# A change to a kernel

A Trainium2 kernel in Tile. Each change is traced through the code before it is run; then its result is given, and at the end why.

## The inputs

From the reference program:

~~~python
kernel_name = 'mk_seq_preln_d2_jaxref_r8_fac3f7'
~~~

The reference program's inputs, by name, type and shape:

~~~text
L0_attn_x: float32 [4, 1024, 128]
L0_attn_wq: float32 [128, 128]
L0_attn_bq: float32 [128]
L0_attn_wk: float32 [128, 128]
L0_attn_bk: float32 [128]
L0_attn_wv: float32 [128, 128]
L0_attn_bv: float32 [128]
L0_attn_wo: float32 [128, 128]
L0_attn_bo: float32 [128]
L0_attn_gamma: float32 [128]
L0_attn_beta: float32 [128]
L0_ffn_w1_w: float32 [512, 128]
L0_ffn_w1_s: float32 [512]
L0_ffn_w2_w: float32 [512, 128]
L0_ffn_w2_s: float32 [512]
L0_ffn_h1_w: float32 [512, 512]
L0_ffn_h1_s: float32 [512]
L0_ffn_h2_w: float32 [512, 512]
L0_ffn_h2_s: float32 [512]
L0_ffn_w3_w: float32 [128, 512]
L0_ffn_w3_s: float32 [128]
L1_attn_Wq: float32 [128, 128]
L1_attn_Wk: float32 [128, 128]
L1_attn_Wv: float32 [128, 128]
L1_attn_Wg: float32 [128, 128]
L1_attn_Wgk1: float32 [128, 16]
L1_attn_Wgk2: float32 [16, 128]
L1_attn_bgk2: float32 [128]
L1_attn_g_norm_w: float32 [16]
L1_attn_Wo: float32 [128, 128]
L1_ffn_W1: float32 [128, 32]
L1_ffn_b1: float32 [32]
L1_ffn_W2: float32 [32, 8]
L1_ffn_b2: float32 [8]
L1_ffn_Wa: float32 [8, 128, 512]
L1_ffn_Wb: float32 [8, 512, 128]
~~~

## The kernel

This version passes the check below. Parts that the changes do not touch are left out, as marked.

~~~python
import math
from collections import deque
from contextlib import ExitStack
import concourse.bass as bass
import concourse.tile as tile
from concourse import mybir
from concourse.masks import make_identity
F32 = mybir.dt.float32
F32R = mybir.dt.float32r
I32 = mybir.dt.int32
AF = mybir.ActivationFunctionType
ALU = mybir.AluOpType
AX = mybir.AxisListType
PSUM = bass.MemoryType.PSUM
P = 128
B, S, E = 4, 1024, 128
NT = B * S // P
TPB = S // P
EPS = 1e-5
class Block:
    def __init__(self, ctx: ExitStack, tc: tile.TileContext, ins, out):
        self.tc, self.nc, self.ins, self.out = tc, tc.nc, ins, out
        nc = self.nc
# ... lines 24 to 38 stand in the diff
        self.nc.sync.dma_start(t, src.partition_broadcast(P))
        return t
    def load(self, src, name):
        t = self.ctile(list(src.shape), name)
        self.nc.sync.dma_start(t, src)
        return t
    def load_later_weights(self):
        nc, ins = self.nc, self.ins
        self.ffn0_w, self.ffn0_s = {}, {}
        for name in ("w1", "w2", "h1", "h2", "w3"):
            w = ins[f"L0_ffn_{name}_w"]
            self.ffn0_w[name] = t = self.ctile([P, w.shape[0] // P, w.shape[1]], f"{name}_nat")
            nc.sync.dma_start(t, w.rearrange("(c p) i -> p c i", p=P))
            with nc.allow_non_contiguous_dma(reason="at most 512 words"):
                self.ffn0_s[name] = self.load(
                    ins[f"L0_ffn_{name}_s"].rearrange("(c p) -> p c", p=P), f"{name}_s"
# ... lines 55 to 59 left out
        self.first_x = [
            [self.ctile([P, 512], f"first{blk}_{h}", F32R) for h in ("hi", "lo")]
            for blk in range(2)
        ]
        self.half_s, self.both_s = self.ctile([P, 4], "half_s"), self.ctile([P, 4], "both_s")
        nc.vector.tensor_scalar(self.half_s, self.ffn0_s["w1"], 0.5, None, ALU.mult)
        nc.vector.tensor_tensor(self.both_s, self.half_s, self.ffn0_s["w2"], ALU.mult)
# ... lines 67 to 69 left out
        self.gla_w = {
            name: self.load(ins[f"L1_attn_{name}"], f"g{name}")
# ... lines 72 to 74 left out
        wo = ins["L1_attn_Wo"].rearrange("(h j) e -> j h e", h=heads)
        self.gla_w["Wo_nat"] = self.load(ins["L1_attn_Wo"], "gWo_nat")
        self.gla_w["Wo"] = t = self.ctile([P, E], "gWo")
        for j in range(wo.shape[0]):
            nc.sync.dma_start(t[j * heads : (j + 1) * heads, :], wo[j])
        self.gla_w["bgk2"] = self.load(ins["L1_attn_bgk2"].unsqueeze(1), "gbgk2")
        self.gla_w["g_norm_w"] = self.row_bcast(ins["L1_attn_g_norm_w"], "gg_norm_w")
        self.mild = self.ctile([1, 1], "mild", I32)
        self.moe_w = {
            "W1": self.load(ins["L1_ffn_W1"], "mW1"),
            "b1": self.load(ins["L1_ffn_b1"].unsqueeze(1), "mb1"),
            "W2": self.load(ins["L1_ffn_W2"], "mW2"),
            "b2": self.row_bcast(ins["L1_ffn_b2"], "mb2"),
        }
    def compare_pieces(self, work):
        nc = self.nc
        def piece(src):
            r = work.tile([P, 512], F32R, name="rounded", tag="hi")
            eq = work.tile([P, 512], F32, name="eq", tag="raw")
            nc.gpsimd.tensor_copy(r, src)
            nc.gpsimd.tensor_tensor(eq, src, r.bitcast(F32), ALU.subtract)
            nc.gpsimd.tensor_scalar(eq, eq, 0.0, None, ALU.is_equal)
            nc.gpsimd.tensor_tensor(self.same, self.same, eq, ALU.mult)
        out = []
        for nat in self.ffn0_w.values():
            flat = nat.rearrange("p c i -> p (c i)")
            for c in range(0, flat.shape[1], 512):
                out.append(lambda c=c, flat=flat: piece(flat[:, c : c + 512]))
        return out
    def turn_pieces(self, bank):
        nc = self.nc
        def piece(k, nat, dst, ic):
            ps = bank()
            oc_n = nat.shape[1]
            for oc in range(oc_n):
                nc.tensor.transpose(
                    ps[:, oc * P : (oc + 1) * P], nat[:, oc, ic * P : (ic + 1) * P], self.ident
                )
            copy = nc.scalar.copy if k % 2 else nc.vector.tensor_copy
            copy(dst[:, ic, :], ps[:, : oc_n * P])
        out = []
        for name, nat in self.ffn0_w.items():
            for ic in range(nat.shape[2] // P):
                out.append(
# ... lines 119 to 142 stand in the diff
        nc.tensor.matmul(ps[0:1, :], self.mhalf[:, 0:1], self.same, start=True, stop=True)
        top = work.tile([1, 1], F32, name="top", tag="top")
        nc.vector.tensor_reduce(top, ps[0:1, :], AX.X, ALU.max)
        nc.vector.tensor_scalar(self.flag, top, -0.5 * P, None, ALU.is_equal)
    def norm_stats(self, pool, src, n):
        nc = self.nc
        st = pool.tile([P, n, 6], F32, name="ln_st", tag=f"ln_st{n}")
        mv = pool.tile([P, n, 2], F32, name="ln_mv", tag=f"ln_mv{n}")
        rs = pool.tile([P, n], F32, name="ln_rs", tag=f"ln_rs{n}")
        for i in range(n):
            nc.vector.bn_stats(st[:, i, :], src[:, i, :])
        for i in range(n):
            nc.vector.bn_aggr(mv[:, i, :], st[:, i, :])
# ... lines 156 to 161 stand in the diff
        )
    def attention(self):
        tc, nc, ins, xs, ident = self.tc, self.nc, self.ins, self.xs, self.ident
        NC, D, T = 16, 8, 64
        NSET = 2
        NT2 = 4
        KH = 512
        scale = 1.0 / math.sqrt(D)
        with ExitStack() as ctx:
            cp = ctx.enter_context(tc.tile_pool(name="a_const", bufs=1))
            batchp = ctx.enter_context(tc.tile_pool(name="a_batch", bufs=2))
            work = ctx.enter_context(tc.tile_pool(name="a_work", bufs=2))
            expp = ctx.enter_context(tc.tile_pool(name="a_exp", bufs=5))
            ps_big = ctx.enter_context(tc.tile_pool(name="a_psb", bufs=3, space=PSUM))
            ps_acc = ctx.enter_context(tc.tile_pool(name="a_psa", bufs=1, space=PSUM))
# ... lines 177 to 195 stand in the diff
                nc.vector.tensor_reduce(
                    take[key],
                    ident.rearrange("p (g h m) -> p g h m", h=2, m=m)[:, :, 1, :],
                    AX.XY,
                    ALU.add,
                )
                nc.vector.tensor_scalar(sign[key], take[key], -2.0, 1.0, ALU.mult, ALU.add)
            ones = ct([P, P], "a_ones", F32R)
            nc.vector.tensor_scalar(ones, ident, 0.0, 1.0, ALU.mult, ALU.add)
            wv = ct([P, 8, 2, D], "wv")
            nc.sync.dma_start(
                wv, ins["L0_attn_wv"].rearrange("i (h l d) -> i h l d", l=2, d=D)
            )
            wo = ct([P, E], "wo")
            nc.sync.dma_start(wo, ins["L0_attn_wo"])
# ... lines 211 to 222 stand in the diff
            for t in vaug:
                nc.gpsimd.memset(t, 1.0)
            for t in mxpad:
                nc.gpsimd.memset(t, 0.0)
            def misc():
                return ps_misc.tile([P, 512], F32, name="misc", tag="misc")
            def prepare(hf):
                bt = {}
                for key in ("q", "k"):
                    bt[key] = batchp.tile([P, NSET, NC, T], F32R, name=f"{key}{hf}", tag=key)
                bt["v"] = vaug[hf % 2]
                bt["xnb"] = batchp.tile([P, NT2, E], F32, name=f"xnb{hf}", tag="xnb")
                xn = batchp.tile([P, NT2, E], F32, name=f"xn{hf}", tag="xn", bufs=1)
# ... lines 236 to 246 stand in the diff
                def turn():
                    ps = misc()
# ... lines 249 to 260 stand in the diff
                                wpad[key][:, c0 + cc, :],
                                xj[:, j],
# ... lines 263 to 283 stand in the diff
                    ps = misc()
                    ps3 = ps.rearrange("p (g n) -> p g n", g=8)
                    for g in range(8):
                        for cl in range(2):
                            nc.tensor.matmul(
                                ps3[cl * T : (cl + 1) * T, g, :],
                                xnT[:, g * T : (g + 1) * T],
                                wv[:, :, cl, :],
                                start=True,
                                stop=True,
                            )
                    nc.vector.tensor_tensor(
                        bt["v"][:, :, :, 0:D],
                        ps3.rearrange("p g (c d) -> p g c d", d=D),
# ... lines 298 to 308 stand in the diff
                qf = bt["q"][:, i].rearrange("p c t -> p (c t)")
                kf = bt["k"][:, i].rearrange("p c t -> p (c t)")
                nm = work.tile([P, 2, 8, 4], F32, name="nm", tag="nm")
                def step(n, jp):
                    ch, kh = n // 2, n % 2
                    need = {("wk", c) for c in range(0, NC, 4)} | {("wq", 2 * ch // 4 * 4)}
                    while not need <= bt["done"]:
                        ahead.popleft()[1]()
                    ps = ps_big.tile([P, 2, KH], F32, name="mx", tag="big")
                    for jj in range(2):
                        j = 2 * jp + jj
                        nc.tensor.matmul(
                            ps[:, jj, :],
                            qf[32 * j : 32 * j + 32, ch * P : (ch + 1) * P],
                            kf[32 * j : 32 * j + 32, kh * KH : (kh + 1) * KH],
# ... lines 324 to 326 left out
                    nc.vector.tensor_reduce(
                        nm[:, kh, ch, 2 * jp : 2 * jp + 2], ps, AX.X, ALU.max, negate=True
                    )
                def place(h):
                    mp = mxpad[h]
                    def turn():
                        ps = misc()
                        for c in range(4):
                            nc.tensor.transpose(ps[:, c * P : (c + 1) * P], mp[:, c, :], ident)
                        nc.scalar.copy(mT[:, h * KH : (h + 1) * KH], ps)
                    sl = slice(4 * h, 4 * h + 4)
                    least = work.tile([P, 4, 4], F32, name="least", tag="least")
                    nc.vector.tensor_tensor(least, nm[:, 0, sl, :], nm[:, 1, sl, :], ALU.min)
                    hi = work.tile([P, 4, 4], F32R, name="mhi", tag="mhi")
                    nc.vector.tensor_copy(hi, least)
                    mp4 = mp.rearrange("p c (j r) -> p c j r", r=32)
                    nc.gpsimd.tensor_copy(mp4[:, :, :, 0], hi.bitcast(F32))
                    nc.gpsimd.tensor_tensor(
                        mp4[:, :, :, 1], least, hi.bitcast(F32), ALU.subtract
                    )
                    after.append((1, turn))
                for n in range(16):
                    for jp in (1, 0):
                        step(n, jp)
                        yield
                    if n % 8 == 7:
                        after.append((0, lambda h=n // 8: place(h)))
            def finish(hf, i, qh, oacc, ctok, xnb):
                got = {}
                def evacuate():
                    got["o"] = work.tile([P, KH], F32, name="o", tag="o", bufs=1)
                    nc.scalar.copy(got["o"], oacc)
                def normalize():
                    ps = misc()
                    for c in range(4):
# ... lines 362 to 380 stand in the diff
                        nc.tensor.transpose(ps[:, h * P : (h + 1) * P], ctok[:, h, :], ident)
                    ctxT = work.tile([P, 2 * P], F32, name="ctxT", tag="ctxT")
                    nc.scalar.copy(ctxT, ps[:, : 2 * P])
                    got["cT"] = ctxT
                def output():
                    ps = misc()
                    for h in range(2):
                        nc.tensor.matmul(
                            ps[:, h * E : (h + 1) * E],
                            got["cT"][:, h * P : (h + 1) * P],
                            wo,
                            start=True,
                            stop=True,
                        )
                    y = work.tile([P, 2, E], F32, name="y", tag="y")
                    nc.vector.tensor_tensor(
                        y,
                        ps[:, : 2 * E].rearrange("p (h e) -> p h e", h=2),
# ... lines 399 to 422 stand in the diff
                        pend["oacc"][32 * j : 32 * j + 32, :],
                        pend["v"][:, j, pend["ch"], :],
                        pend["p"][j // 2][:, j % 2, :],
                        start=pend["ch"] == 0,
                        stop=pend["ch"] == 7,
# ... lines 428 to 430 left out
            n_half = NT // NT2
            sets = [(hf, i) for hf in range(n_half) for i in range(NSET)]
            after = deque()
            ahead = deque()
            mTs = {}
            halves = {}
            compare = []
            LEAD = 10
            def all_maxima():
# ... lines 440 to 446 stand in the diff
            manual.__enter__()
            for _ in range(LEAD):
                for jp in range(2):
# ... lines 450 to 464 stand in the diff
                if i == 0 and hf + 1 < n_half:
                    halves[hf + 1], todo = prepare(hf + 1)
                    ahead.extend(todo)
# ... lines 468 to 478 stand in the diff
                for qh in range(2):
                    oacc = ps_acc.tile([P, KH], F32, name="oacc", tag="oacc")
                    for ch in range(8):
                        mT = mTs[s]
                        pt = []
                        for jp in range(2):
                            ps = ps_big.tile([P, 2, KH], F32, name="sc", tag="big")
                            for jj in range(2):
                                rows = slice(32 * (2 * jp + jj), 32 * (2 * jp + jj) + 32)
                                nc.tensor.matmul(
                                    ps[:, jj, :],
                                    kf[rows, ch * P : (ch + 1) * P],
                                    qf[rows, qh * KH : (qh + 1) * KH],
# ... lines 492 to 494 left out
                            for jj in range(2):
                                rows = slice(32 * (2 * jp + jj), 32 * (2 * jp + jj) + 32)
                                nc.tensor.matmul(
                                    ps[:, jj, :],
                                    ones[rows, :],
                                    mT[rows, qh * KH : (qh + 1) * KH],
                                    start=False,
                                    stop=True,
                                )
                            pr = expp.tile([P, 2, KH], F32, name="pr", tag="pr")
                            nc.scalar.activation(pr, ps, AF.Exp, scale=scale)
                            pt.append(pr)
                            next(follow, None)
                            if jp:
                                if pend:
                                    weighted(pend)
                            else:
                                others()
                        pend = dict(
                            oacc=oacc, v=cur["v"][:, 4 * i : 4 * i + 4], ch=ch, p=pt,
                            finish=(lambda a=(hf, i, qh, oacc, ctok, cur["xnb"]): finish(*a))
                            if ch == 7 else None,
                        )
# ... lines 518 to 526 stand in the diff
        xn = keep
        if xn is None:
            xn = pool.tile([P, n, E], F32, name=f"{tag}n", tag=f"{tag}n")
        out = pool.tile([P, n * P], F32, name=f"{tag}T", tag=f"{tag}T")
        for h in range(0, n, 4):
            ps = ps_pool.tile([P, 512], F32, name=f"{tag}ps", tag="turn")
            for k in range(4):
                self.norm_apply(xn[:, h + k, :], src[:, h + k, :], mv, rs, h + k)
                nc.tensor.transpose(ps[:, k * P : (k + 1) * P], xn[:, h + k, :], self.ident)
            nc.vector.tensor_copy(out[:, h * P : (h + 4) * P], ps)
        return out
    def ffn0(self, behind):
        tc, nc, xs, ident = self.tc, self.nc, self.xs, self.ident
        FC, TB = 4, 512
        w_nat = self.ffn0_w
        with ExitStack() as ctx:
            cp = ctx.enter_context(tc.tile_pool(name="f_const", bufs=1))
            work = ctx.enter_context(tc.tile_pool(name="f_work", bufs=2))
# ... lines 545 to 547 left out
            for name in ("w1", "w2", "h1", "h2", "w3"):
                nat = w_nat[name]
                oc_n, ic_n = nat.shape[1], nat.shape[2] // P
                t = cp.tile([P, ic_n, oc_n * P], F32, name=f"{name}T", tag=f"{name}T")
                for ic in range(ic_n):
                    ps = ps_t.tile([P, 512], F32, name="wps", tag="turn")
                    for oc in range(oc_n):
                        nc.tensor.transpose(
                            ps[:, oc * P : (oc + 1) * P], nat[:, oc, ic * P : (ic + 1) * P], ident
# ... lines 557 to 560 left out
            def linear(name, src, oc):
                ps = ps_m.tile([P, TB], F32, name="mm", tag="mm")
                n = wT[name].shape[1]
                for ic in range(n):
                    nc.tensor.matmul(
                        ps,
                        wT[name][:, ic, oc * P : (oc + 1) * P],
                        src[:, ic, :],
# ... lines 569 to 575 left out
            turned = self.turned_norm(work, ps_t, xs[:, 0:4, :], "f", 4)
            for blk in range(n_blocks):
                xT = turned.unsqueeze(1)
                h = work.tile([P, FC, TB], F32, name="h", tag="h")
                for oc in range(FC):
# ... lines 581 to 583 left out
                    nc.scalar.activation(sg, gate, AF.Silu, scale=col("w1", oc))
                    nc.vector.scalar_tensor_tensor(
                        h[:, oc, :], val, col("w2", oc), sg, ALU.mult, ALU.mult
                    )
                if blk + 1 < n_blocks:
                    n1 = 4 * (blk + 1)
# ... lines 590 to 602 left out
    def ffn0_rounded(self, behind):
        tc, nc, xs, ident = self.tc, self.nc, self.xs, self.ident
# ... lines 605 to 607 left out
        with ExitStack() as ctx:
            work = ctx.enter_context(tc.tile_pool(name="r_work", bufs=2))
# ... lines 610 to 622 left out
            def bank():
                return ps_m.tile([P, TB], F32, name="mm", tag="mm")
            def products(name, out, src, ic, n_ic):
                for h, half in enumerate(src):
                    for oc, ps in out.items():
                        nc.tensor.matmul(
                            ps,
                            wT[name][:, ic, oc * P : (oc + 1) * P],
                            half,
                            start=ic == 0 and h == 0,
                            stop=ic == n_ic - 1 and h == 1,
                        )
            def norm(blk):
                src = xs[:, 4 * blk : 4 * blk + 4, :]
                got = {}
                def stats():
                    got["ln"] = self.norm_stats(work, src, 4)
                def apply():
                    got["xn"] = xn = work.tile([P, 4, E], F32, name="xn", tag="xn", bufs=1)
                    for k in range(4):
                        self.norm_apply(xn[:, k, :], src[:, k, :], *got["ln"], k)
                def turn():
                    x2 = halves("x", 2)
                    ps = ps_t.tile([P, TB], F32, name="tps", tag="turn")
                    for k in range(4):
                        nc.tensor.transpose(ps[:, k * P : (k + 1) * P], got["xn"][:, k, :], ident)
                    nc.scalar.copy(x2[0], ps)
                    nc.vector.tensor_tensor(x2[1], ps, x2[0].bitcast(F32), ALU.subtract)
                    return x2
                return stats, apply, turn
# ... lines 653 to 716 left out
            for blk in range(n_blocks):
                h, h_next, gp = h_next, None, [nothing] * 5
                x2 = []
# ... lines 720 to 748 left out
    def add_turned(self, ps_pool, yT, n0):
        nc = self.nc
        ps = ps_pool.tile([P, 512], F32, name="yps", tag="turn")
        for k in range(4):
            nc.tensor.transpose(ps[:, k * P : (k + 1) * P], yT[:, k * P : (k + 1) * P], self.ident)
        xt = self.xs[:, n0 : n0 + 4, :]
        nc.vector.tensor_tensor(xt, ps.rearrange("p (k e) -> p k e", k=4), xt, ALU.add)
    def gla(self):
        tc, nc, xs, ident = self.tc, self.nc, self.xs, self.ident
        H, HK, HV, GLR, HB = 8, 16, 16, 16, 512
        NH = S // HB
        with ExitStack() as ctx:
            cp = ctx.enter_context(tc.tile_pool(name="g_const", bufs=1))
            batchp = ctx.enter_context(tc.tile_pool(name="g_batch", bufs=2))
            work = ctx.enter_context(tc.tile_pool(name="g_work", bufs=2))
# ... lines 764 to 766 left out
            def ct(shape, name):
                return cp.tile(shape, F32, name=name, tag=name)
            nat = self.gla_w
# ... lines 770 to 800 left out
            def bank(name):
                return ps_t.tile([P, HB], F32, name=name, tag="turn")
            def prepare(b):
                n0 = b * TPB
# ... lines 805 to 832 left out
            for b in range(B):
                xT, qT, kT, dec = cur
                acc = [ps_o.tile([P, HB], F32, name=f"acc{hb}", tag=f"acc{hb}") for hb in range(NH)]
                def gather(a, qhs):
                    for hb in range(NH):
                        for jq in range(4):
                            nc.tensor.matmul(
                                acc[hb][32 * jq : 32 * jq + 32, :],
                                sel[:, a].rearrange("p a h -> p (a h)"),
                                qhs[jq][:, hb * HB : (hb + 1) * HB],
                                start=a == 0,
                                stop=a == 3,
                            )
                pend = None
                for a in range(4):
                    qhs = []
                    for jq in range(4):
# ... lines 850 to 864 left out
                        qh = work.tile([P, S], F32, name="qh", tag="qh", bufs=8)
# ... lines 866 to 884 left out
                for hb in range(NH):
# ... lines 886 to 906 left out
                    n0 = b * TPB + 4 * hb
                    xt = xs[:, n0 : n0 + 4, :]
# ... lines 909 to 921 left out
    def gla_decay(self, blk, pool, ps_pool):
        nc, GLR, HB = self.nc, 16, 512
        nat = self.gla_w
# ... lines 925 to 928 left out
        src = self.xs[:, 4 * blk : 4 * blk + 4, :]
        got = {}
        def stats():
            got["ln"] = self.norm_stats(pool, src, 4)
        def apply():
            got["xn"] = xn = pool.tile([P, 4, E], F32, name="dn", tag="dn")
            for k in range(4):
                self.norm_apply(xn[:, k, :], src[:, k, :], *got["ln"], k)
        def turn():
            ps = ps_pool.tile([P, HB], F32, name="dps", tag="turn")
            for k in range(4):
                nc.tensor.transpose(ps[:, k * P : (k + 1) * P], got["xn"][:, k, :], self.ident)
            nc.scalar.copy(xT, ps)
        def rank():
            ps = ps_pool.tile([P, HB], F32, name="lps", tag="turn")
            nc.tensor.matmul(ps[:GLR], nat["Wgk1"], xT, start=True, stop=True)
            got["lr"] = lr = pool.tile([GLR, HB], F32, name="lr", tag="lr")
            nc.scalar.copy(lr, ps[:GLR])
        def logs():
            ps = ps_pool.tile([P, HB], F32, name="zps", tag="turn")
            nc.tensor.matmul(ps, nat["Wgk2"], got["lr"], start=True, stop=True)
            got["low"] = low = pool.tile([P, HB], F32, name="low", tag="low")
            got["dec"] = dec = pool.tile([P, HB], F32, name="dec", tag="dec")
# ... lines 952 to 969 left out
        ps = ps_pool.tile([P, 512], F32, name="fps", tag="turn")
# ... lines 971 to 980 left out
    def gla_chunked(self, beside):
        tc, nc, xs, ident = self.tc, self.nc, self.xs, self.ident
        H, HK, HV, HB, C = 8, 16, 16, 512, self.C
        NH, PC = S // HB, HB // C
        with ExitStack() as ctx:
            cp = ctx.enter_context(tc.tile_pool(name="c_const", bufs=1))
            batchp = ctx.enter_context(tc.tile_pool(name="c_batch", bufs=2))
            work = ctx.enter_context(tc.tile_pool(name="c_work", bufs=2))
# ... lines 989 to 991 left out
            def ct(shape, name):
                return cp.tile(shape, F32, name=name, tag=name)
            nat = self.gla_w
# ... lines 995 to 1024 left out
            def bank(name):
                return ps_t.tile([P, HB], F32, name=name, tag="turn")
# ... lines 1027 to 1070 left out
            def scores(un, m):
                res = []
                for half in range(2):
                    ps = ps_a.tile([P, 2, 2, 2, C], F32, name="att", tag="att")
                    for cc in range(2):
                        ch = 2 * m + cc
                        for h in range(2):
                            rows = slice(32 * (2 * half + h), 32 * (2 * half + h) + 32)
# ... lines 1079 to 1097 left out
            for u in range(NH * B):
# ... lines 1099 to 1103 left out
                for c in range(PC):
# ... lines 1105 to 1113 left out
                    last = hb == NH - 1 and c == PC - 1
# ... lines 1115 to 1145 left out
                            add = work.tile([P, P], F32, name="add", tag="add")
# ... lines 1147 to 1177 left out
                n0 = b * TPB + 4 * hb
                xt = xs[:, n0 : n0 + 4, :]
# ... lines 1180 to 1183 left out
    def moe(self, within=None):
        tc, nc, ins, xs = self.tc, self.nc, self.ins, self.xs
        Z, K, RH, FF, FC, TB = 8, 3, 32, 512, 4, 512
        with ExitStack() as ctx:
            cp = ctx.enter_context(tc.tile_pool(name="m_const", bufs=1))
            batchp = ctx.enter_context(tc.tile_pool(name="m_batch", bufs=2))
            small = ctx.enter_context(tc.tile_pool(name="m_small", bufs=2))
            def ct(shape, name, dtype=F32):
                return cp.tile(shape, dtype, name=name, tag=name)
# ... lines 1193 to 1209 left out
            def route(b, xT, ps_t):
# ... lines 1211 to 1224 left out
                pr = small.tile([P, Z], F32, name="pr", tag="pr")
# ... lines 1226 to 1256 left out
                at = small.tile([P, K], F32, name="at", tag="at")
# ... lines 1258 to 1262 left out
                for k in range(K):
                    wa = batchp.tile([P, FF], F32, name=f"wa{k}", tag=f"wa{k}")
                    wb = batchp.tile([P, FC * E], F32, name=f"wb{k}", tag=f"wb{k}")
                    for t, src in ((wa, wa_rows), (wb, wb_rows)):
                        nc.gpsimd.indirect_dma_start(
                            out=t,
                            out_offset=None,
                            in_=src,
                            in_offset=bass.IndirectOffsetOnAxis(ap=at_i[:, k : k + 1], axis=0),
                        )
                    nc.vector.tensor_scalar(wb, wb, wt[:, k : k + 1], None, ALU.mult)
                    zones.append((wa.rearrange("d (p c) -> d c p", c=FC), wb))
                return zones
            def prepare(b, ps_t):
                x_b = xs[:, b * TPB : (b + 1) * TPB, :]
                xn = batchp.tile([P, TPB, E], F32, name="xn", tag="xn")
                xT = self.turned_norm(batchp, ps_t, x_b, "m", TPB, keep=xn)
                zones = route(b, xT, ps_t)
                nc.gpsimd.tensor_tensor(x_b, x_b, xn, ALU.add)
                return xT, zones
            dst = self.out.rearrange("b s e -> (b s) e").rearrange("(n p) e -> p n e", p=P)
            got = []
            if within:
                within(lambda banks: got.append(prepare(0, banks)))
            work = ctx.enter_context(tc.tile_pool(name="m_work", bufs=2))
# ... lines 1288 to 1290 left out
            cur = got[0] if got else prepare(0, ps_t)
            for b in range(B):
                xT, zones = cur
                for hb in range(S // TB):
# ... lines 1295 to 1297 left out
                    def down():
                        n, g = pend.pop(0)
                        k, fc = steps[n]
                        nc.tensor.matmul(
                            zT,
                            zones[k][1][:, fc * E : (fc + 1) * E],
# ... lines 1304 to 1307 left out
                    for n, (k, fc) in enumerate(steps):
# ... lines 1309 to 1318 left out
                        pend.append((n, g))
# ... lines 1320 to 1323 left out
                    while pend:
                        down()
                    zS = work.tile([P, TB], F32, name="zS", tag="zS")
                    nc.vector.tensor_copy(zS, zT)
                    n0 = b * TPB + 4 * hb
                    self.add_turned(ps_t, zS, n0)
                    nc.sync.dma_start(dst[:, n0 : n0 + 4, :], xs[:, n0 : n0 + 4, :])
# ... lines 1331 to 1337 stand in the diff
            result = "it is the result of a comparison: 0 or 1"
            rounded = tc.nc.values_load(k.flag, skip_runtime_bounds_check_because=result)
            with tc.If(rounded > 0) as cmp:
                k.with_decays(k.ffn0_rounded)
            with cmp.Else():
                k.with_decays(k.ffn0)
# ... lines 1344 to 1349 left out
_INS = [
    "L0_attn_x", "L0_attn_wq", "L0_attn_bq", "L0_attn_wk", "L0_attn_bk", "L0_attn_wv",
# ... lines 1352 to 1358 left out
def kernel(**inputs):
# ... lines 1360 to 1370 left out
    out = nc.dram_tensor("out_0", (B, S, E), F32, kind="ExternalOutput").ap()
# ... lines 1372 to 1375 left out
~~~

## The check

Each version is built for the chip and then run in the instruction-level simulator with its race detector on. The run must end, and the outputs must be finite and agree with the reference within bounds. A version can fail by a data race, a semaphore race, a deadlock, NaN or inf, wrong values, a read of memory that it has not written, or a refusal by the build. The simulator fills memory that was never written with NaN and refuses most reads of bytes that still belong to an earlier tile. Tile gives a tile its slot at its first write; tiles of one tag take their slots in the order in which the code first writes them, while other ready work may be reordered; a deadlock over slots is found when the kernel is built. The race detector takes semaphore waits and drains, with what follows from them, as order. Queue order serves between TensorE's matmuls and transposes, except in the row-tile case below; on another engine it does not order a compute instruction's write after an earlier compute instruction's read, whatever the distance. It also counts as data races, when nothing orders them, two engines on one PSUM bank and 32-partition quadrant, reads included; two matmuls from different row tiles of one tiling mode into one bank and quadrant; and two Pool instructions in which different Q7 cores both read or both write the same 16 partitions, the cores being counted from each operand's start partition. A wait on an engine's compute instruction covers its earlier compute instructions. Most reads of SBUF or PSUM bytes last written under another tensor's name are refused, padding included.

## Change 1, to the kernel above

~~~diff
--- before.py
+++ after.py
@@ -24,15 +24,16 @@
         self.const = ctx.enter_context(tc.tile_pool(name="const", bufs=1))
         self.xs = self.ctile([P, NT, E], "xs")
         self.ident = self.ctile([P, P], "ident")
+        self.load_x(ins["L0_attn_x"], 0, 1)
         make_identity(nc, self.ident)
         self.mhalf = self.ctile([P, 16], "mhalf")
         nc.gpsimd.memset(self.mhalf, -0.5)
     def ctile(self, shape, name, dtype=F32):
         return self.const.tile(shape, dtype, name=name, tag=name)
-    def load_x(self, x):
+    def load_x(self, x, first, last):
         src = x.rearrange("b s e -> (b s) e").rearrange("(n p) e -> p n e", p=P)
         h = TPB // 2
-        for n in range(0, NT, h):
+        for n in range(first * h, last * h, h):
             self.nc.sync.dma_start(self.xs[:, n : n + h, :], src[:, n : n + h, :])
     def row_bcast(self, src, name):
         t = self.ctile([P, src.shape[0]], name)
@@ -119,24 +120,21 @@
                     lambda k=len(out), nat=nat, dst=self.ffn0_r[name], ic=ic: piece(k, nat, dst, ic)
                 )
         return out
-    def first_pieces(self, work, bank):
-        nc, out = self.nc, []
+    def first_pieces(self, work, keep, bank):
+        nc, out, turns = self.nc, [], []
         for blk, x2 in enumerate(self.first_x):
             src = self.xs[:, 4 * blk : 4 * blk + 4, :]
-            got = {}
-            def norm(src=src, got=got):
-                mv, rs = self.norm_stats(work, src, 4)
-                got["xn"] = xn = work.tile([P, 4, E], F32, name="xn", tag="raw")
-                for k in range(4):
-                    self.norm_apply(xn[:, k, :], src[:, k, :], mv, rs, k)
-            def turn(x2=x2, got=got):
+            xn = keep.tile([P, 4, E], F32, name=f"first_xn{blk}", tag=f"first_xn{blk}")
+            stats, gather, apply = self.norm_pieces(work, src, 4, xn)
+            def turn(x2=x2, xn=xn):
                 ps = bank()
                 for k in range(4):
-                    nc.tensor.transpose(ps[:, k * P : (k + 1) * P], got["xn"][:, k, :], self.ident)
+                    nc.tensor.transpose(ps[:, k * P : (k + 1) * P], xn[:, k, :], self.ident)
                 nc.scalar.copy(x2[0], ps)
                 nc.vector.tensor_tensor(x2[1], ps, x2[0].bitcast(F32), ALU.subtract)
-            out += [(0, norm), (1, turn)]
-        return out[0::2] + out[1::2]
+            out += [(0, f, 1) for f in stats] + [(0, gather, 1), (0, apply, 2)]
+            turns.append((1, turn, 1))
+        return out + turns
     def set_flag(self, work, bank):
         nc = self.nc
         ps = bank()
@@ -156,6 +154,26 @@
         nc.vector.tensor_scalar(rs, mv[:, :, 1], EPS, None, ALU.add)
         nc.gpsimd.tensor_tensor(rs, rs, self.mhalf[:, :n], ALU.pow)
         return mv, rs
+    def norm_pieces(self, pool, src, n, dst):
+        nc = self.nc
+        st = pool.tile([P, n, 6], F32, name="lp_st", tag=f"ln_st{n}")
+        mv = pool.tile([P, n, 2], F32, name="lp_mv", tag=f"ln_mv{n}")
+        rs = pool.tile([P, n], F32, name="lp_rs", tag=f"ln_rs{n}")
+        def stats(i):
+            for k in (i, i + 1):
+                nc.vector.bn_stats(st[:, k, :], src[:, k, :])
+        def gather():
+            for i in range(n):
+                nc.vector.bn_aggr(mv[:, i, :], st[:, i, :])
+            nc.vector.tensor_scalar(rs, mv[:, :, 1], EPS, None, ALU.add)
+            nc.gpsimd.tensor_tensor(rs, rs, self.mhalf[:, :n], ALU.pow)
+        def apply():
+            for i in range(n):
+                nc.gpsimd.tensor_scalar(
+                    dst[:, i, :], src[:, i, :], mv[:, i, 0:1], rs[:, i : i + 1],
+                    ALU.subtract, ALU.mult,
+                )
+        return [lambda i=i: stats(i) for i in range(0, n, 2)], gather, apply
     def norm_apply(self, dst, src, mv, rs, i):
         self.nc.vector.tensor_scalar(
             dst, src, mv[:, i, 0:1], rs[:, i : i + 1], ALU.subtract, ALU.mult
@@ -177,19 +195,31 @@
             ps_misc = ctx.enter_context(tc.tile_pool(name="a_psm", bufs=1, space=PSUM))
             def ct(shape, name, dtype=F32):
                 return cp.tile(shape, dtype, name=name, tag=name)
-            wpad = {}
-            for key in ("wq", "wk"):
-                nat = ct([P, NC, D], f"{key}_nat")
+            wpad, b4 = {}, {}
+            nats, rows = {}, {}
+            for key, bkey in (("wk", "bk"), ("wq", "bq")):
+                nats[key] = nat = ct([P, NC, D], f"{key}_nat")
                 nc.sync.dma_start(nat, ins[f"L0_attn_{key}"].rearrange("i (c d) -> i c d", d=D))
+                rows[key] = ct([NC, D], f"{bkey}_row")
+                nc.sync.dma_start(
+                    rows[key], ins[f"L0_attn_{bkey}"].rearrange("(c d) -> c d", d=D)
+                )
+            for key in ("wk", "wq"):
                 wp = ct([P, NC, 4, D], f"{key}_pad")
-                nc.vector.tensor_copy(wp, nat.unsqueeze(2).to_broadcast([P, NC, 4, D]))
+                nc.vector.tensor_copy(wp, nats[key].unsqueeze(2).to_broadcast([P, NC, 4, D]))
                 wpad[key] = wp.rearrange("p c r d -> p c (r d)")
-            b4 = {"wq": ct([P, NC], "bq4"), "wk": ct([P, NC], "bk4")}
-            for key, bkey in (("wq", "bq"), ("wk", "bk")):
-                src = ins[f"L0_attn_{bkey}"].rearrange("(c d) -> d c", d=D)
-                with nc.allow_non_contiguous_dma(reason="128 words"):
-                    for j in range(16):
-                        nc.scalar.dma_start(b4[key][D * j : D * j + D, :], src)
+                wide = ct([NC, 16, D], f"{key}_wide")
+                nc.vector.tensor_copy(wide, rows[key].unsqueeze(1).to_broadcast([NC, 16, D]))
+                ps = ps_misc.tile([P, 512], F32, name="b4ps", tag="misc")
+                nc.tensor.matmul(
+                    ps[:, :NC],
+                    wide.rearrange("c j d -> c (j d)"),
+                    ident[:NC, :NC],
+                    start=True,
+                    stop=True,
+                )
+                b4[key] = ct([P, NC], f"{key}_b4")
+                nc.vector.tensor_copy(b4[key], ps[:, :NC])
             take, sign = {}, {}
             for key, m in (("wq", D), ("wk", 2 * D)):
                 take[key], sign[key] = ct([P, 1], f"{key}_take"), ct([P, 1], f"{key}_sign")
@@ -211,12 +241,13 @@
             bvb = ct([P, 8, D], "bvb")
             bsrc = ins["L0_attn_bv"].rearrange("(h l d) -> l h d", l=2, d=D)
             for cl in range(2):
-                nc.scalar.dma_start(
+                nc.sync.dma_start(
                     bvb[cl * T : (cl + 1) * T], bsrc[cl].partition_broadcast(T)
                 )
             bo_b, gamma_b, beta_b = (
                 self.row_bcast(ins[f"L0_attn_{k}"], f"{k}_b") for k in ("bo", "gamma", "beta")
             )
+            self.load_x(ins["L0_attn_x"], 1, NT // NT2)
             self.load_later_weights()
             vaug = [ct([P, 8, 8, 32], f"vaug{i}") for i in range(2)]
             mxpad = [ct([P, 4, P], f"mxpad{i}") for i in range(2)]
@@ -236,11 +267,9 @@
                 xnT = batchp.tile([P, NT2 * P], F32, name=f"xnT{hf}", tag="xnT", bufs=1)
                 x_h = xs[:, hf * NT2 : (hf + 1) * NT2, :]
                 got = {}
-                def stats():
-                    got["ln"] = self.norm_stats(work, x_h, NT2)
+                stats, gather, on_pool = self.norm_pieces(work, x_h, NT2, xn)
                 def apply():
-                    for n in range(NT2):
-                        self.norm_apply(xn[:, n, :], x_h[:, n, :], *got["ln"], n)
+                    on_pool()
                     nc.gpsimd.tensor_tensor(
                         bt["xnb"], xn, bo_b.unsqueeze(1).to_broadcast([P, NT2, E]), ALU.add
                     )
@@ -249,12 +278,10 @@
                     for n in range(NT2):
                         nc.tensor.transpose(ps[:, n * P : (n + 1) * P], xn[:, n, :], ident)
                     nc.scalar.copy(xnT, ps)
-                def project(key, c0):
-                    bt["done"].add((key, c0))
-                    ps = misc()
-                    ps3 = ps.rearrange("p (c n) -> p c n", c=4)
+                def products(ps, key, c0, cn):
+                    ps3 = ps.rearrange("p (c n) -> p c n", c=cn)
                     xj = xnT.rearrange("p (i j t) -> p j i t", j=4, t=T)
-                    for cc in range(4):
+                    for cc in range(cn):
                         for j in range(4):
                             nc.tensor.matmul(
                                 ps3[32 * j : 32 * j + 32, cc, :],
@@ -263,21 +290,39 @@
                                 start=True,
                                 stop=True,
                             )
+                    bias = b4[key][:, c0 : c0 + cn].unsqueeze(2).unsqueeze(3)
+                    return (
+                        ps3.rearrange("p c (i t) -> p c i t", t=T),
+                        bias.to_broadcast([P, cn, NSET, T]),
+                    )
+                def project(key, c0):
+                    bt["done"].add((key, c0))
+                    ps, bias = products(misc(), key, c0, 4)
                     raw = work.tile([P, 4, NSET, T], F32, name="raw", tag="raw")
-                    nc.vector.tensor_tensor(
-                        raw,
-                        ps3.rearrange("p c (i t) -> p c i t", t=T),
-                        b4[key][:, c0 : c0 + 4].unsqueeze(2).unsqueeze(3)
-                        .to_broadcast([P, 4, NSET, T]),
-                        ALU.add,
-                    )
+                    nc.vector.tensor_tensor(raw, ps, bias, ALU.add)
                     hi = work.tile([P, 4, NSET, T], F32R, name="hi", tag="hi")
-                    nc.vector.tensor_scalar(hi, raw, sign[key], None, ALU.mult)
+                    nc.gpsimd.tensor_scalar(hi, raw, sign[key], None, ALU.mult)
                     nc.gpsimd.tensor_scalar(raw, raw, take[key], None, ALU.mult)
                     nc.gpsimd.tensor_tensor(
                         bt[key[1]][:, :, c0 : c0 + 4, :].rearrange("p i c t -> p c i t"),
                         hi.bitcast(F32),
                         raw,
+                        ALU.add,
+                    )
+                def project8(key, c0):
+                    bt["done"] |= {(key, c0), (key, c0 + 4)}
+                    ps = ps_big.tile([P, 2 * KH], F32, name="pj", tag="big")
+                    ps, bias = products(ps, key, c0, 8)
+                    raw = expp.tile([P, 8, NSET, T], F32, name="raw8", tag="pr")
+                    nc.vector.tensor_tensor(raw, ps, bias, ALU.add)
+                    hi = expp.tile([P, 8, NSET, T], F32R, name="hi8", tag="pr")
+                    nc.scalar.activation(hi, raw, AF.Copy, scale=sign[key])
+                    nc.vector.scalar_tensor_tensor(
+                        bt[key[1]][:, :, c0 : c0 + 8, :].rearrange("p i c t -> p c i t"),
+                        raw,
+                        take[key],
+                        hi.bitcast(F32),
+                        ALU.mult,
                         ALU.add,
                     )
                 def values():
@@ -298,11 +343,22 @@
                         bvb.unsqueeze(1).to_broadcast([P, 8, 8, D]),
                         ALU.add,
                     )
-                todo = [(0, stats), (0, apply), (1, turn)]
-                for k in ("wk", "wq"):
-                    todo += [(1, lambda k=k, c=c: project(k, c)) for c in range(0, NC, 4)]
-                todo += [(1, values)]
                 bt["done"] = set()
+                todo = [(0, f, 1) for f in stats]
+                if hf == 0:
+                    todo += [(0, gather, 1), (0, on_pool, 1), (1, turn, 1)]
+                    for k in ("wk", "wq"):
+                        todo += [(1, lambda k=k, c=c: project8(k, c), 1) for c in (0, 8)]
+                    todo += [(1, values, 1), (0, lambda: nc.gpsimd.tensor_tensor(
+                        bt["xnb"], xn, bo_b.unsqueeze(1).to_broadcast([P, NT2, E]), ALU.add
+                    ), 1)]
+                else:
+                    todo += [(0, gather, 1), (0, apply, 3), (1, turn, 2)]
+                    for k in ("wk", "wq"):
+                        todo += [
+                            (1, lambda k=k, c=c: project(k, c), 3) for c in range(0, NC, 4)
+                        ]
+                    todo += [(1, values, 1)]
                 return bt, todo
             def maxima(s, bt, i):
                 mTs[s] = mT = work.tile([P, NC * T], F32R, name="mT", tag="mT")
@@ -362,19 +418,20 @@
                         nc.tensor.transpose(
                             ps[:, c * P : (c + 1) * P], got["o"][:, c * P : (c + 1) * P], ident
                         )
-                    ps4 = ps.rearrange("p (c j r) -> p c j r", c=4, r=32)
-                    rc = work.tile([P, 4, 4], F32, name="rc", tag="rc")
+                    got["ps"] = ps4 = ps.rearrange("p (c j r) -> p c j r", c=4, r=32)
+                    got["rc"] = rc = work.tile([P, 4, 4], F32, name="rc", tag="rc")
                     nc.vector.reciprocal(rc, ps4[:, :, :, D])
+                    divide(0)
+                def divide(cl):
                     cv = ctok.rearrange("p h (q c l d) -> p q l c h d", q=2, l=2, d=D)
-                    for cl in range(2):
-                        rows = slice(cl * T, (cl + 1) * T)
-                        for jl in range(2):
-                            nc.vector.tensor_tensor(
-                                cv[jl * T : (jl + 1) * T, qh, cl],
-                                ps4[rows, :, jl::2, 0:D],
-                                rc[rows, :, jl::2].unsqueeze(3).to_broadcast([T, 4, 2, D]),
-                                ALU.mult,
-                            )
+                    rows = slice(cl * T, (cl + 1) * T)
+                    for jl in range(2):
+                        nc.vector.tensor_tensor(
+                            cv[jl * T : (jl + 1) * T, qh, cl],
+                            got["ps"][rows, :, jl::2, 0:D],
+                            got["rc"][rows, :, jl::2].unsqueeze(3).to_broadcast([T, 4, 2, D]),
+                            ALU.mult,
+                        )
                 def project():
                     ps = misc()
                     for h in range(2):
@@ -399,24 +456,26 @@
                         xnb[:, 2 * i : 2 * i + 2, :],
                         ALU.add,
                     )
-                    got["y"] = y
-                    got["ln"] = self.norm_stats(work, y, 2)
-                def residual():
-                    y = got["y"]
                     z = work.tile([P, 2, E], F32, name="z", tag="z")
-                    for h in range(2):
-                        self.norm_apply(z[:, h, :], y[:, h, :], *got["ln"], h)
-                    n0 = hf * NT2 + 2 * i
-                    xt = xs[:, n0 : n0 + 2, :]
-                    def row(t):
-                        return t.unsqueeze(1).to_broadcast([P, 2, E])
-                    nc.gpsimd.tensor_tensor(z, z, row(gamma_b), ALU.mult)
-                    nc.gpsimd.tensor_tensor(z, z, row(beta_b), ALU.add)
-                    nc.gpsimd.tensor_tensor(xt, xt, z, ALU.add)
+                    (stats,), gather, apply = self.norm_pieces(work, y, 2, z)
+                    def statistics():
+                        stats()
+                        gather()
+                    def residual():
+                        apply()
+                        n0 = hf * NT2 + 2 * i
+                        xt = xs[:, n0 : n0 + 2, :]
+                        def row(t):
+                            return t.unsqueeze(1).to_broadcast([P, 2, E])
+                        nc.gpsimd.tensor_tensor(z, z, row(gamma_b), ALU.mult)
+                        nc.gpsimd.tensor_tensor(z, z, row(beta_b), ALU.add)
+                        nc.gpsimd.tensor_tensor(xt, xt, z, ALU.add)
+                    after.extendleft([(0, residual), (0, statistics)])
                 evacuate()
                 after.append((1, normalize))
+                after.append((0, lambda: divide(1)))
                 if qh:
-                    after.extend([(1, project), (1, output), (0, residual)])
+                    after.extend([(1, project), (1, output)])
             def weighted(pend):
                 for j in range(4):
                     nc.tensor.matmul(
@@ -440,7 +499,7 @@
                 for s, (hf, i) in enumerate(sets):
                     yield from maxima(s, halves[hf], i)
             halves[0], todo = prepare(0)
-            for _, f in todo:
+            for _, f, _ in todo:
                 f()
             follow = all_maxima()
             manual = tc.manual_schedule(engines={mybir.EngineType.PE})
@@ -450,15 +509,21 @@
                     next(follow)
                 while after:
                     after.popleft()[1]()
+            step = [0, 0, 0]
             def others():
                 free = True
-                for queue in (after, ahead):
-                    if queue and (free or not queue[0][0]):
-                        banks, f = queue.popleft()
-                        f()
-                        free = free and not banks
-                if free and not ahead and compare:
+                step[0] += 1
+                if after:
+                    banks, f = after.popleft()
+                    f()
+                    free = not banks
+                if ahead and step[0] >= step[1] and (free or not ahead[0][0]):
+                    _, f, gap = ahead.popleft()
+                    step[1] = step[0] + gap
+                    f()
+                if compare and step[0] >= step[2]:
                     compare.pop(0)()
+                    step[2] = step[0] + 3
             pend = None
             for s, (hf, i) in enumerate(sets):
                 cur = halves[hf]
@@ -468,11 +533,11 @@
                     if hf == 1:
                         compare.extend(self.compare_pieces(work))
                 elif i == 0:
-                    first = self.first_pieces(work, misc)
-                    ahead.extend(first[:2])
-                    ahead.extend((1, f) for f in self.turn_pieces(misc))
-                    ahead.extend(first[2:])
-                    ahead.append((1, lambda: self.set_flag(work, misc)))
+                    first = self.first_pieces(work, batchp, misc)
+                    ahead.extend(first[:-2])
+                    ahead.extend((1, f, 1) for f in self.turn_pieces(misc))
+                    ahead.extend(first[-2:])
+                    ahead.append((1, lambda: self.set_flag(work, misc), 1))
                 qf = cur["q"][:, i].rearrange("p c t -> p (c t)")
                 kf = cur["k"][:, i].rearrange("p c t -> p (c t)")
                 ctok = work.tile([P, 2, E], F32, name="ctok", tag="ctok")
@@ -518,9 +583,8 @@
             manual.__exit__(None, None, None)
             weighted(pend)
             assert not compare
-            for queue in (ahead, after):
-                while queue:
-                    queue.popleft()[1]()
+            while ahead or after:
+                (ahead or after).popleft()[1]()
     def turned_norm(self, pool, ps_pool, src, tag, n, keep=None):
         nc = self.nc
         mv, rs = self.norm_stats(pool, src, n)
@@ -1331,7 +1395,6 @@
 def tile_block(tc, ins, out):
     with ExitStack() as ctx:
         k = Block(ctx, tc, ins, out)
-        k.load_x(ins["L0_attn_x"])
         k.attention()
         with ExitStack() as decay:
             k.gla_decay_setup(decay.enter_context(tc.tile_pool(name="d_const", bufs=1)))
~~~

### Trace

1. Hunks in order.
 - `load_x` takes `first, last`. Group 0 is loaded in the constructor, the rest in `attention`.
 - `first_pieces` uses `norm_pieces` and new tags `first_xn0/1` in `a_batch`.
 - `norm_pieces` is new: VectorE statistics, Pool pow and apply.
 - Biases come from `[16, 8]` rows, widened and turned by a matmul in bank `misc`.
 - `bvb` moves to the sync queue. `project8` is new, using tags `big` and `pr`.
 - `todo` entries become triples. `normalize` is split with `divide(1)`.
 - The statistics at the end of `output` become `statistics`, pushed with `residual` on the left of `after`.
 - `others` gains gaps. The final drain is rewritten.

2. Loads. `h = TPB // 2 = 4`. `load_x(x, 0, 1)` covers tiles 0 to 3, and `load_x(x, 1, 8)` covers n = 4, 8, ..., 28. All 32 tiles are written once, and `self.xs` exists before the first call.

3. Biases. Does the matmul reproduce the old layout? `wide` is `[16, 16, 8]`, flattened to `[16, 128]`. Against `ident[:16, :16]` the product at (8j+d, c) is b[8c+d]. The old DMAs put that same value at partition `D * j + d`, column c. The operands lie on partitions 0 to 15, all written, and VectorE evacuates the bank. This closes.

4. `project8`. The `big` tile is 1024 fp32 per partition, two banks. Eight outputs of 128 columns each stay inside a bank (cc 3 ends at column 512). `raw8` and `hi8` are 4 KiB, the size of `pr`. The result raw·take + hi matches the old sum. The ACTIVATE scale may be a per-partition pointer, as the Trainium skill's "ScalarE: Activation LUTs" states. PSUM stays at 6 + 1 + 1 = 8 banks.

5. `norm_pieces`. For n = 4 the statistics run on pairs (0,1) and (2,3). For n = 2 one closure results, which `(stats,)` unpacks. `mv` and `rs` are filled by `gather` before `apply`. Pool touches only SBUF, every operand starting at partition 0. The closures in `first_pieces` bind per block, and `first[:-2]` leaves out exactly the two turns.

6. Space. The new `first_xn` tags add 2 tags × 2 bufs × 2 KiB = 8 KiB, and the small constants add a little over 1 KiB. The full total cannot be formed, because constants are left out.

7. Queue shapes. The forced pop `ahead.popleft()[1]()` still picks the function from a triple. `extendleft([(0, residual), (0, statistics)])` leaves `statistics` leftmost, then `residual`, which is the right order. `divide(1)` sits directly behind `normalize`, and `normalize` clears `free`, so `others` puts no `ahead` bank user between them. A forced pop could emit one, but `divide(1)` depends only on the transposes and earlier VectorE work, so the old `misc` tile can still be released.

8. Does the longer `after` queue still deliver `mT` in time? The scores of half qh read `mT[rows, qh * KH : (qh + 1) * KH]`, and that half is written only by `turn` inside `place(qh)`. `others()` pops one `after` entry per ch, at jp = 0. Number the calls in a set k = 0 to 15, with k = 8·qh + ch. Each ch calls `next(follow)` twice, so 2k+1 calls in the set precede `others` k.

9. The lead. `for _ in range(LEAD)` with two jp gives 20 steps before set 0. In `maxima` the append stands after the `yield`, so `place(0)` is appended on the resume at step 17 and `place(1)` on the resume at step 33. `place(0)` and its turn drain inside the lead loop. `place(1)` is appended when 20 + N = 33, so N = 13. That is the call just before `others` k = 6.

10. Set 0, first trip: nothing is pending from an earlier set. k = 6 pops `place(1)`, which appends `turn`, and k = 7 pops `turn`. The scores of qh = 1 start at k = 8. This is in time by one trip.

11. Set 1, old code. The finish of set 0, qh = 1 runs in `weighted(pend)` at k = 0, jp = 1, after `others` 0. Then k = 1 normalize, 2 project, 3 output, 4 residual, 5 empty, 6 place, 7 turn. That was just in time.

12. Set 1, new code:
 - k = 1 `normalize`, k = 2 `divide(1)`, k = 3 `project`
 - k = 4 `output`, which pushes two entries on the left
 - k = 5 `statistics`
 - before k = 6, `place(1)` is appended, so the queue is [residual, place]; k = 6 pops `residual`
 - k = 7 pops `place`, which appends `turn`
 - k = 8 pops `turn`

 At k = 8 the jp = 0 scores are traced before `others()`. Their second group reads `mT[rows, 512:1024]` for rows 0 to 63 while the only writer, `nc.scalar.copy(mT[:, h * KH : (h + 1) * KH], ps)`, has not been traced.

13. Can something save it? The `free` test never delays or hastens `after`, and forced pops touch only `ahead`. `LEAD = 10` is unchanged. `manual_schedule` keeps TensorE in code order, and Tile sees a read followed by a later write, so it makes the copy wait for the read. The lines left out of `weighted` hold the finish call; the printed `finish` key fires only for ch 7. The miss stands.

14. What is read? `mT` has two slots. Set 1 takes the second, whose upper half nothing in this pool has written: NaN fill. In set 2 the slot was set 0's, so the same read meets bytes under another tile's name. Other deadline: `place(0)` of the next set is appended at N = 29, before k = 14. By then qh = 0's `normalize` and `divide(1)` are gone (k = 9, 10), so k = 14 and 15 serve it in time.

15. Remaining places. `compare` holds Pool-only pieces, and at one per three steps from hf = 1 there is ample room before the assert. The final drain empties `ahead` and then `after`; `set_flag` needs nothing from the last residual.

16. Weighing. Two extra entries in `after` push the turn of `mT`'s second half from k = 7 to k = 8, just after its first reader. This follows from trace order and holds on every schedule, starting in set 1. The forecast is a read of unwritten `mT` bytes. The cause is the unwritten read, and the following set reads another tile's bytes.

Verdict before the run: it reads memory that it has not written, or goes out of bounds (chance of passing: 6 in 100).

### Result

The version was refused by the build.

~~~text
AssertionError: scalar_tensor_tensor: out lowers to [[2048, 128], [64, 8], [1024, 2], [1, 64]], which has 3 free dimensions of more than one element; the compiler back end takes at most two besides the partition dimension (contiguous dimensions merge: slice or rearrange the operand so that they do, or issue one scalar_tensor_tensor per outer index) (the compiler back end: "ScalarTensorTensor instruction requires 2D or 3D inputs")
  line 1398, in tile_block: k.attention()
  line 503, in attention: f()
  line 351, in <lambda>: todo += [(1, lambda k=k, c=c: project8(k, c), 1) for c in (0, 8)]
  line 320, in project8: nc.vector.scalar_tensor_tensor(
~~~

## Trying a fix

The message refuses the `scalar_tensor_tensor` that the change added in `project8`. Its output spans all of NSET: 8 chunks at step 64, 2 sets at step 1024, 64 elements. Ordered c, i, t, none merge, so three free dimensions exceed two. Reordering only moves the misfit to `raw`, whose set stride is 64 and chunk stride 128. One instruction per set lets the output merge to 512 and leaves `raw` and `hi` two dimensions. Step 12 also found a real fault behind it: `place(1)` and its `turn` come after `residual`, so `mT` is late. Both must go leftmost in `after`, giving k = 6 and 7. That shifts which calls block banks: recounted, `values` with gaps of 3 can slip to k = 2 of its half, while `weighted` reads it at k = 1. Leftovers of `ahead` must therefore be emitted when a half begins.

~~~diff
--- before.py
+++ after.py
@@ -318,12 +318,13 @@
                     hi = expp.tile([P, 8, NSET, T], F32R, name="hi8", tag="pr")
                     nc.scalar.activation(hi, raw, AF.Copy, scale=sign[key])
-                    nc.vector.scalar_tensor_tensor(
-                        bt[key[1]][:, :, c0 : c0 + 8, :].rearrange("p i c t -> p c i t"),
-                        raw,
-                        take[key],
-                        hi.bitcast(F32),
-                        ALU.mult,
-                        ALU.add,
-                    )
+                    for si in range(NSET):
+                        nc.vector.scalar_tensor_tensor(
+                            bt[key[1]][:, si, c0 : c0 + 8, :],
+                            raw[:, :, si, :],
+                            take[key],
+                            hi[:, :, si, :].bitcast(F32),
+                            ALU.mult,
+                            ALU.add,
+                        )
                 def values():
                     ps = misc()
@@ -401,5 +402,5 @@
                         mp4[:, :, :, 1], least, hi.bitcast(F32), ALU.subtract
                     )
-                    after.append((1, turn))
+                    after.appendleft((1, turn))
                 for n in range(16):
                     for jp in (1, 0):
@@ -407,5 +408,5 @@
                         yield
                     if n % 8 == 7:
-                        after.append((0, lambda h=n // 8: place(h)))
+                        after.appendleft((0, lambda h=n // 8: place(h)))
             def finish(hf, i, qh, oacc, ctok, xnb):
                 got = {}
@@ -528,4 +529,6 @@
             for s, (hf, i) in enumerate(sets):
                 cur = halves[hf]
+                while i == 0 and ahead:
+                    ahead.popleft()[1]()
                 if i == 0 and hf + 1 < n_half:
                     halves[hf + 1], todo = prepare(hf + 1)
~~~

Each per-set output merges to one run of 512 and its inputs keep two free dimensions, so the refusal goes. The second half of `mT` is traced at k = 7, before its reader at k = 8; `residual` moves to k = 8, before the next `normalize`. Draining `ahead` puts `values` before its first `weighted`. What remains is whether SBUF holds the extra 8 KiB of `first_xn` tiles and whether the Pool forms are accepted; neither total nor left-out lines can be checked. Chance of passing: 72 in 100.

The patched version passed the check.

The run confirms that the build takes the per-set `scalar_tensor_tensor` and that the whole passes; it was not run on a chip. The patch cures the refusal. The queue and drain hunks were not tested alone, and their counts rest on a `finish` call in left-out lines. "Both must go leftmost" is too strong: one entry for `statistics` and `residual` also frees a call. The drain gives up the spacing of leftover pieces.

## Why change 1 failed

The rule comes from the message: `scalar_tensor_tensor` takes at most two free dimensions of more than one element, after contiguous ones merge. Before the change the final write with this rearrange was a `tensor_tensor`, and the printed kernel passed with it.

The second rule is of trace order: a tile's writer has to be traced before its reader, since Tile makes a write traced later wait for the read. For the upper half of `mT` that means `turn` by k = 7. The old `after` queue had one call to spare at k = 5; the two added entries use it and one more.

On a chip. The build refuses this version, so no program exists and nothing reaches a chip.

The trace in hindsight. Step 4 went wrong. It checked banks, tile sizes and the ACTIVATE scale, then compared only the sum, without lowering the output of `nc.vector.scalar_tensor_tensor(`. The shape `[P, NSET, NC, T]` and the rearrange to `p c i t` were printed, and they give three dimensions that do not merge.

Steps 8 to 12 recount correctly, given that the left-out lines of `weighted` call `finish`. That second fault was traced, not run: the build stopped first, and the patched version, which moves `place` and `turn` to the left of `after`, passed. No run shows the `mT` read by itself. Step 16 erred in forecasting that read as the result: the build refused the version before any read could run.

To carry over. When an edit replaces a `tensor_tensor` by `scalar_tensor_tensor`, or gives it a rearranged slice, write out each operand's step and count pairs, merge what is contiguous, and count the free dimensions that remain against two.
